# Patch embedding, decayed attention and routed softmax attention over 64 images

A Trainium2 kernel in raw Bass, and a series of changes to it. Each change is traced through the code, then its result is given.

The kernel runs 64 images through a software pipeline written by hand. Each engine walks the same sequence of slots and, in slot n, runs each of its steps on the image that lies a fixed lag behind n: 32 slots are peeled, a loop covers the remaining rounds of 16, and a tail, as long as the engine's largest lag, drains the pipeline. The sync engine loads, shifts, stacks and stores; the tensor engine multiplies into eight PSUM banks; the vector and scalar engines evacuate and normalise; Pool builds weight sets, copies the chosen set and prepares residual rows. Many buffers are rings of 2, 4, 8 or 16 places. Counting semaphores, most of them awaited at values computed from the image number, order producers and consumers across engines.

## The kernel

This version passes the check below. Parts that the changes do not touch are left out, as marked.

~~~python
from contextlib import ExitStack
import concourse.bass as bass
from concourse import mybir
B, C, H, P, D = 64, 3, 196, 14, 128
N = H // P
S = N * N + 1
T = (S + 1) // 2
SP = 2 * T
IN = C * P * P
HEADS, DK = 8, 16
KV = (8, 4, 1)
ROWS = C * P
SHIFTS = 3
STEPS = (P + SHIFTS - 1) // SHIFTS
KROWS = SHIFTS * ROWS
LR, DECAY, EPS = 0.1, 0.9, 1e-05
RING = 16
PEEL = 32
BATCH = 4
SPLIT = 4
BIAS_ROW = SPLIT * DK + 2
CHUNK = 2 * SP
F32 = mybir.dt.float32
F32R = mybir.dt.float32r
I32 = mybir.dt.int32
ALU = mybir.AluOpType
ACT = mybir.ActivationFunctionType
AX = mybir.AxisListType
class Image:
    def __init__(self, round_, ring):
        self.round, self.ring = round_, ring
    @property
    def i(self):
        return self.round * RING + self.ring
    def back(self, lag):
        return Image(self.round + (self.ring - lag) // RING, (self.ring - lag) % RING)
    def exists(self):
        return not isinstance(self.round, int) or 0 <= self.i < B
    def has(self, earlier):
        return not isinstance(self.round, int) or self.i >= earlier
    def use(self, places):
        return self.round * (RING // places) + self.ring // places + 1
def run_slots(engine, slot, lag):
    for n in range(PEEL):
        slot(Image(n // RING, n % RING))
    with engine.Fori(PEEL // RING, B // RING) as turn:
        for u in range(RING):
            slot(Image(turn, u))
    for n in range(B, B + lag):
        slot(Image(n // RING, n % RING))
def two(ap):
    return ap.rearrange("p (t e) -> p t e", t=2)
def column(of):
    return of.rearrange("(d a) -> d a", a=1)
def keys(kt):
    return T if kt == 0 else S - T
SHIFTED, PATCHED, TURNED, ADDED, ROUTED = 2, 3, 4, 5, 9
PROJECTED, STACKED, MAXED, TOPPED, MIXING, ENDING, STORED = 10, 11, 12, 13, 14, 15, 16
IMGS, TURNS = 4, 8
def tower(nc, ins, out):
    with ExitStack() as ctx:
        sb = lambda name, shape, dt=F32: ctx.enter_context(nc.sbuf_tensor(name, shape, dt))
        sem = lambda name: ctx.enter_context(nc.semaphore(name))
        image = ins["x"]
        ident = sb("ident", [128, 128])
        w_rows, w_perm = sb("w_rows", [128, IN]), sb("w_perm", [128, STEPS, 128])
        w_tok = sb("w_tok", [128, STEPS, D])
# ... lines 68 to 119 left out
        ps = ctx.enter_context(nc.psum_tensor("ps", [128, 8, 512], F32))
# ... lines 121 to 155 left out
        IMG_DMAS, SHIFT_DMAS, STACK_DMAS = 16 * C, 16 * (SHIFTS - 1), 16 * SPLIT
        block = ctx.enter_context(nc.Block())
        def batch_of(b):
            return b.round * (RING // BATCH) + b.ring // BATCH + 1
        @block.sync
        def _(sp):
            sp.dma_start(w_rows[:, :], ins["L0_tok_W"]).then_inc(w_rows_in, 16)
            sp.wait_ge(img_padded, IMGS)
            def shift(b):
                place = img[b.ring % IMGS]
                sp.wait_ge(img_in[b.ring % IMGS], IMG_DMAS * b.use(IMGS))
                for g in range(1, SHIFTS):
                    width = N * H - g * STEPS
                    sp.dma_start(place[g::SHIFTS, 0:width],
                                 place[0::SHIFTS, g * STEPS:N * H]).then_inc(img_shifted[b.ring % IMGS], 16)
            def stack_up(b):
                sp.wait_ge(lo_ready, b.i + 1)
                if b.has(4):
                    sp.wait_ge(e_done, 8 * b.i - 24)
                if b.ring < 4 and not b.has(4):
                    sp.wait_ge(stack_set, 4)
                for s, (q_half, k_half) in enumerate(((0, 2), (0, 3), (1, 2), (1, 3))):
                    sp.dma_start(stack[b.ring % 4][s:SPLIT * DK:SPLIT, :, :, :].bitcast(F32),
                                 qk[b.ring % 2][:, q_half:k_half + 1:k_half - q_half, :].bitcast(F32)
                                 ).then_inc(stacked[b.ring % 4], 16)
            def store(b):
                sp.wait_ge(h2_ready, b.i + 1)
                for t in range(2):
                    sp.dma_start(out[bass.ds(b.i, 1), t * T:t * T + keys(t), :].rearrange("a s e -> (a s) e"),
                                 h1[b.ring][0:keys(t), t, :]).then_inc(stored[b.ring], 16)
            def bias_rows(b):
                sp.wait_ge(top_ready, b.i + 1)
                sp.dma_start(stack[b.ring % 4][BIAS_ROW:BIAS_ROW + 2, :, 0, :].bitcast(F32),
                             top_rows[b.ring % 2][:, :].bitcast(F32)).then_inc(top_in[b.ring % 4], 16)
            def load(b):
                if b.has(IMGS):
                    sp.wait_ge(cols_ready, b.i - IMGS + 1)
                for c in range(C):
                    src = image[bass.ds(b.i, 1), c, :, :].rearrange("a (i p) w -> (a p) i w", p=P)
                    r0 = SHIFTS * P * c
                    sp.dma_start(img[b.ring % IMGS][r0:r0 + SHIFTS * P:SHIFTS, 0:N * H].rearrange("p (i w) -> p i w", w=H),
                                 src).then_inc(img_in[b.ring % IMGS], 16)
            def ffn_weights(i):
                set_of = sets[:, i * 4 * D:(i + 1) * 4 * D].rearrange("p (w e) -> p w e", w=4)
                sp.dma_start(raw[i][0][:, :], ins[f"L0_ffn_wq{i}"]).then_inc(ffn_in, 16)
                sp.dma_start(raw[i][1][:, :], ins[f"L0_ffn_wk{i}"]).then_inc(ffn_in, 16)
                v_to = set_of[:, 2, :] if KV[i] == HEADS else raw[i][2][:, :]
                sp.dma_start(v_to, ins[f"L0_ffn_wv{i}"]).then_inc(ffn_in, 16)
                sp.dma_start(set_of[:, 3, :], ins[f"L0_ffn_wo{i}"]).then_inc(ffn_in, 16)
            def routing_weights():
                for to, name in ((r_w1, "r_w1"), (r_w2, "r_w2")):
                    sp.dma_start(to[:, :], ins[f"L0_ffn_{name}"]).then_inc(ffn_in, 16)
                sp.dma_start(r_b1[:, :], column(ins["L0_ffn_r_b1"])).then_inc(ffn_in, 16)
                sp.dma_start(r_b2[:, :], ins["L0_ffn_r_b2"].rearrange("(a k) -> a k", a=1)).then_inc(ffn_in, 16)
            def slot(n):
                plan = [(stack_up, n.back(STACKED)), (store, n.back(STORED)), (bias_rows, n.back(TOPPED)),
                        (shift, n.back(1)), (load, n)]
                for step, b in plan:
                    if b.exists():
                        step(b)
                if isinstance(n.round, int) and 3 <= n.i < 3 + len(KV):
                    ffn_weights(n.i - 3)
                if isinstance(n.round, int) and n.i == 3 + len(KV):
                    routing_weights()
            run_slots(sp, slot, STORED)
            for j in range(RING):
                sp.wait_ge(stored[j], 32 * B // RING)
        @block.gpsimd
        def _(pool):
            nc.gpsimd.memset(ident[:, :], 0.0).then_inc(pool_step, 1)
            nc.gpsimd.iota(steps_i[:, 0:2], pattern=[[T, 2]], base=0, channel_multiplier=1).then_inc(pool_step, 1)
            nc.gpsimd.iota(steps_i[:, 2:3], pattern=[[0, 1]], base=-1, channel_multiplier=-1).then_inc(pool_step, 1)
            nc.gpsimd.memset(decay[:, :], DECAY).then_inc(pool_step, 1)
            nc.gpsimd.memset(causal[:, :], LR).then_inc(pool_step, 1)
            nc.gpsimd.memset(eps[:, :], EPS)
            nc.gpsimd.memset(ones[:, :], 1.0)
            nc.gpsimd.memset(half[:, :], -0.5).then_inc(half_ready, 1)
            pool.wait_ge(pool_step, 5)
            nc.gpsimd.affine_select(out=ident[:, :], in_=ident[:, :], compare_op=ALU.not_equal, fill=1.0, base=0,
                                    pattern=[[-1, 128]], channel_multiplier=1).then_inc(pool_step, 1)
            nc.gpsimd.tensor_copy(steps_f[:, :], steps_i[:, :]).then_inc(pool_step, 1)
            nc.gpsimd.affine_select(out=causal[:, :], in_=causal[:, :], compare_op=ALU.is_ge, fill=0.0,
                                    base=-1, pattern=[[1, SP]], channel_multiplier=-1).then_inc(pool_step, 1)
            pool.wait_ge(pool_step, 8)
            nc.gpsimd.tensor_tensor(powers[:, :], decay[:, :], steps_f[:, :], ALU.pow).then_inc(pool_step, 1)
            pool.wait_ge(half_ready, 1)
            def set_stack_rows():
                pool.wait_ge(pool_step, 9)
                for j in range(4):
                    nc.gpsimd.memset(stack[j][SPLIT * DK:, :, 0, :].bitcast(F32), 0.0)
                    nc.gpsimd.memset(stack[j][SPLIT * DK:, :, 1, :].bitcast(F32), 1.0).then_inc(stack_set, 1)
                pool.wait_ge(stack_set, 4)
            def build_sets():
                pool.wait_ge(ffn_in, 16 * 16)
                for i, n in enumerate(KV):
                    rep = HEADS // n
                    set_of = sets[:, i * 4 * D:(i + 1) * 4 * D].rearrange("p (w e) -> p w e", w=4)
                    nc.gpsimd.tensor_copy(set_of[:, 0, :].rearrange("p (d h) -> p d h", d=DK),
                                          raw[i][0][:, :].rearrange("p (h d) -> p d h", d=DK))
                    for g in range(rep):
                        last = nc.gpsimd.tensor_copy(
                            set_of[:, 1, :].rearrange("p (d r g) -> p d r g", d=DK, g=rep)[:, :, :, g],
                            raw[i][1][:, :].rearrange("p (r d) -> p d r", d=DK))
                        if n == HEADS:
                            continue
                        last = nc.gpsimd.tensor_copy(
                            set_of[:, 2, :].rearrange("p (r g d) -> p r g d", d=DK, g=rep)[:, :, g, :],
                            raw[i][2][:, :].rearrange("p (r d) -> p r d", d=DK))
                last.then_inc(sets_built, 1)
                pool.wait_ge(sets_built, 1)
            def weights_of(b):
                which = pool.value_load(choice[0:1, b.ring:b.ring + 1], min_val=0, max_val=len(KV) - 1)
                return pool.snap(which * 4 * D)
            def copy_qk(b):
                if b.ring % BATCH == 0:
                    pool.wait_ge(chosen_ready, batch_of(b))
                    nc.gpsimd.tensor_tensor(chosen[:, :], is2_1[:, :], not0[:, :], ALU.mult).then_inc(product_ready, 1)
                    pool.wait_ge(half_ready, 1)
                    pool.wait_ge(product_ready, batch_of(b))
                    nc.gpsimd.tensor_copy(choice[:, b.ring:b.ring + BATCH], chosen[:, :]).then_inc(choice_ready, 1)
                    pool.wait_ge(half_ready, 1)
                    pool.wait_ge(choice_ready, batch_of(b))
                first_column = weights_of(b)
                if b.has(2):
                    pool.wait_ge(qk_done, b.i - 1)
                nc.gpsimd.tensor_copy(w_in[b.ring % 2][:, :, :].rearrange("p w e -> p (w e)"),
                                      sets[:, bass.ds(first_column, 2 * D)]).then_inc(w_copied, 1)
            def copy_v(b):
                first_column = weights_of(b)
                if b.has(2):
                    pool.wait_ge(v_done, b.i - 1)
                if b.has(4):
                    pool.wait_ge(fin_done, b.i - 3)
                nc.gpsimd.tensor_copy(wv_in[b.ring % 2][:, :],
                                      sets[:, bass.ds(first_column + 2 * D, D)]).then_inc(wv_copied, 1)
                nc.gpsimd.tensor_copy(wo_in[b.ring % 4][:, :],
                                      sets[:, bass.ds(first_column + 3 * D, D)]).then_inc(wo_copied, 1)
            def spread2(b):
                pool.wait_ge(mv2_done, b.i + 1)
                nc.gpsimd.tensor_tensor(var2[:, :], mv2[:, :, 1], eps[:, :], ALU.add).then_inc(var2_done, 1)
                pool.wait_ge(var2_done, b.i + 1)
                if b.has(1):
                    pool.wait_ge(norm2_done, b.i)
                nc.gpsimd.tensor_tensor(rstd2[:, :], var2[:, :], half[:, :], ALU.pow).then_inc(rstd2_done, 1)
# ... lines 300 to 311 left out
                pool.wait_ge(shift1_done, b.i + 1)
                for t in range(2):
                    last = nc.gpsimd.tensor_scalar(xhat1[b.ring % 2][:, t, :], h0[:, t * D:(t + 1) * D],
                                                   rstd1[:, t:t + 1], shift1[:, t:t + 1], ALU.mult, ALU.add)
                last.then_inc(norm1_done, 1)
            def keep_h0(b):
                pool.wait_ge(attn_in, 16 * 9)
                pool.wait_ge(h0_ready, b.i + 1)
                if b.has(RING):
                    pool.wait_ge(stored[b.ring], 32 * b.round)
                nc.gpsimd.tensor_tensor(h1[b.ring][:, :, :], two(h0[:, :]), bo_rows[:, :, :], ALU.add).then_inc(kept, 1)
            def slot(n):
                plan = [(copy_qk, n.back(PROJECTED)), (copy_v, n.back(TOPPED)), (spread2, n.back(ADDED)),
                        (normalise1, n.back(PATCHED)), (keep_h0, n.back(PATCHED))]
                for step, b in plan:
                    if b.exists():
                        step(b)
                if isinstance(n.round, int) and n.i == ROUTED - 2:
                    build_sets()
            set_stack_rows()
            run_slots(pool, slot, TOPPED)
        @block.tensor
        def _(pe):
            pe.wait_ge(pool_step, 6)
            pe.wait_ge(dve_step, 1)
            for s in range(STEPS):
                last = nc.tensor.transpose(ps[:, s, 0:D], w_perm[:, s, :], ident[:, :])
            last.then_inc(pe_step, 1)
            pe.wait_ge(attn_in, 16 * 9)
# ... lines 341 to 368 left out
            def turn_normed1(b):
                pe.wait_ge(norm1_done, b.i + 1)
                if b.has(1):
                    pe.wait_ge(u_ready, b.i)
                for t in range(2):
                    last = nc.tensor.transpose(ps[:, CY, t * T:(t + 1) * T], xhat1[b.ring % 2][:, t, :], ident[0:T, 0:T])
                last.then_inc(turned1, 1)
            def project_z(b):
                pe.wait_ge(x1t_ready, b.i + 1)
                topped = b.back(TOPPED - TURNED)
                if topped.exists():
                    pe.wait_ge(top_ready, topped.i + 1)
                nc.tensor.matmul(ps[:, CY, 0:SP], w_kq[:, :], x1t[:, :], start=True, stop=True).then_inc(z_done, 1)
            def scores(b):
                pe.wait_ge(z_ready, b.i + 1)
                routing = b.back(ROUTED - TURNED)
                if routing.ring % BATCH == 0 and routing.exists():
                    pe.wait_ge(hid_ready, batch_of(routing))
                nc.tensor.matmul(ps[0:T, CY, 0:SP], zt[:, 0:T], x1t[:, :], start=True, stop=True)
                nc.tensor.matmul(ps[0:T, CY, SP:SP + T], zt[:, T:SP], x1t[:, T:SP],
                                 start=True, stop=True).then_inc(scores_done, 1)
            def weigh(b):
                pe.wait_ge(att_ready, b.i + 1)
                xhat = xhat1[b.ring % 2]
                nc.tensor.matmul(ps[:, CY, 0:T], xhat[:, 0, :], att[:, 0:T], start=True, stop=True)
                nc.tensor.matmul(ps[:, CY, T:SP], xhat[:, 0, :], att[:, T:SP], start=True, stop=False)
                nc.tensor.matmul(ps[:, CY, T:SP], xhat[:, 1, :], att[:, SP:SP + T],
                                 start=False, stop=True).then_inc(u_done, 1)
            def attend_out(b):
                pe.wait_ge(u_ready, b.i + 1)
                ended = b.back(ENDING + 1 - ADDED)
                if ended.exists():
                    pe.wait_ge(h2_ready, ended.i + 1)
                elif b.has(1):
                    pe.wait_ge(x2t_ready, b.i)
                for t in range(2):
                    last = nc.tensor.matmul(ps[0:T, CZ, t * D:(t + 1) * D], ut[:, t * T:(t + 1) * T], w_vo[:, :],
                                            start=True, stop=True)
                last.then_inc(out_done, 1)
            def turn_normed2(b):
                pe.wait_ge(norm2_done, b.i + 1)
                ended = b.back(ENDING - ADDED)
                if ended.exists():
                    pe.wait_ge(mixed_ready, ended.i + 1)
                for t in range(2):
                    last = nc.tensor.transpose(ps[:, CZ, t * T:(t + 1) * T], xhat2[:, t, :], ident[0:T, 0:T])
                last.then_inc(turned2, 1)
            def route_hidden(b):
                pe.wait_ge(x2t_ready, b.i + BATCH)
                ended = b.back(ENDING - ROUTED)
                if ended.exists():
                    pe.wait_ge(mix_ready, ended.i + 1)
                if not b.has(BATCH):
                    pe.wait_ge(w1_ready, 1)
                    pe.wait_ge(ffn_in, 16 * 16)
                nc.tensor.matmul(ps[0:D // 4, MIX, 400:400 + BATCH], r_w1_mean[:, :], sums[:, b.ring % TURNS:b.ring % TURNS + BATCH],
                                 start=True, stop=True).then_inc(hid_done, 1)
            def route_logits(b):
                turned = b.back(TURNED - ROUTED)
                if not turned.exists():
                    pe.wait_ge(hid_ready, batch_of(b))
                for j in range(BATCH):
                    at = 400 + j * len(KV)
                    last = nc.tensor.matmul(ps[0:1, MIX, at:at + len(KV)], hidden[:, j:j + 1], r_w2[:, :],
                                            start=True, stop=True)
                last.then_inc(log_done, 1)
            def project_qk(b):
                pe.wait_ge(w_copied, b.i + 1)
                topped = b.back(TOPPED - PROJECTED)
                if topped.exists():
                    pe.wait_ge(v_ready, topped.i + 1)
                else:
                    pe.wait_ge(h0_ready, b.i + 1 + PROJECTED - PATCHED)
                    if b.has(1):
                        pe.wait_ge(lo_ready, b.i)
                nc.tensor.matmul(ps[:, CX, 0:SP], w_in[b.ring % 2][:, 0, :], x2t[b.ring % TURNS][:, :], start=True, stop=True)
                nc.tensor.matmul(ps[:, CX, SP:2 * SP], w_in[b.ring % 2][:, 1, :], x2t[b.ring % TURNS][:, :],
                                 start=True, stop=True).then_inc(qk_done, 1)
            def project_v(b):
                pe.wait_ge(wv_copied, b.i + 1)
                patched = b.back(PATCHED - TOPPED)
# ... lines 450 to 460 left out
            def max_scores(b, c):
                if c == 0:
                    pe.wait_ge(stacked[b.ring % 4], STACK_DMAS * b.use(4))
                if b.has(1) or c >= 2:
                    pe.wait_ge(m_read, 8 * b.i + c - 1)
# ... lines 466 to 472 left out
            def turn_top(b):
                pe.wait_ge(split_done, b.i + 1)
                if b.has(1):
                    pe.wait_ge(top_ready, b.i)
                added = b.back(ADDED - TOPPED)
                if added.exists():
                    pe.wait_ge(u_ready, added.i + 1)
                for t in range(2):
                    last = nc.tensor.transpose(ps[:, CY, SP + t * T:SP + (t + 1) * T], top_halves[:, t, :], ident[0:T, 0:T])
                last.then_inc(top_turned, 1)
            def key_scores(b, c):
                if c == 0:
                    pe.wait_ge(top_in[b.ring % 4], 16 * b.use(4))
                if b.has(1) or c >= 2:
                    pe.wait_ge(exp_done, 8 * b.i + c - 1)
                kt = (c // 2) % 2
                for j in range(2):
                    h = 4 * (c // 4) + 2 * (c % 2) + j
                    last = nc.tensor.matmul(ps[0:T, E0 + c % 2, j * SP:(j + 1) * SP],
                                            stack[b.ring % 4][:, h, 1, kt * T:(kt + 1) * T],
                                            stack[b.ring % 4][:, h, 0, :], start=True, stop=True)
                last.then_inc(e_done, 1)
            def mix_values(b, g):
                if g == 0:
                    routed = b.back(ROUTED - MIXING)
                    if routed.ring % BATCH == 0 and routed.exists():
                        pe.wait_ge(log_ready, batch_of(routed))
                    pe.wait_ge(v_ready, b.i + 1)
                    if b.has(1):
                        pe.wait_ge(mix_ready, b.i)
                pe.wait_ge(exp_done, 8 * b.i + 4 * g + 4)
                for kt in range(2):
                    for j in range(4):
                        c = 4 * g + 2 * kt + j // 2
                        last = nc.tensor.matmul(ps[32 * j:32 * j + 32, MIX, g * SP:(g + 1) * SP],
                                                v_ones[b.ring % 2][0:keys(kt), kt, 4 * g + j, :],
                                                prob[0:keys(kt), c, (j % 2) * SP:(j % 2 + 1) * SP],
                                                start=(kt == 0), stop=(kt == 1))
                last.then_inc(pv_done, 1)
            def row_mix(b):
                pe.wait_ge(mix_ready, b.i + 1)
                added = b.back(ADDED - ENDING)
                if added.exists():
                    pe.wait_ge(h1_ready, added.i + 1)
                elif b.has(1):
                    pe.wait_ge(h2_ready, b.i)
# ... lines 519 to 523 left out
            def turn_mixed(b):
                pe.wait_ge(mixed_ready, b.i + 1)
                for t in range(2):
                    last = nc.tensor.transpose(ps[:, CZ, SP + t * T:SP + (t + 1) * T], mixed[:, t, :], ident[0:T, 0:T])
                last.then_inc(mixed_turned, 1)
            def project_out(b):
                pe.wait_ge(mixed_t_ready, b.i + 1)
                pe.wait_ge(wo_copied, b.i + 1)
                added = b.back(ADDED - ENDING)
                if added.exists():
                    pe.wait_ge(x2t_ready, added.i + 1)
                for t in range(2):
                    last = nc.tensor.matmul(ps[0:T, CZ, t * D:(t + 1) * D], mixed_t[:, t * T:(t + 1) * T],
                                            wo_in[b.ring % 4][:, :], start=True, stop=True)
                last.then_inc(fin_done, 1)
            def slot(n):
                patched, turned, added = n.back(PATCHED), n.back(TURNED), n.back(ADDED)
                projected, maxed, topped = n.back(PROJECTED), n.back(MAXED), n.back(TOPPED)
                mixing, ending = n.back(MIXING), n.back(ENDING)
                routing = n.back(ROUTED) if n.back(ROUTED).ring % BATCH == 0 else Image(-1, 0)
                plan = [
                    (max_scores, maxed, 0), (key_scores, mixing, 0), (max_scores, maxed, 1), (key_scores, mixing, 1),
                    (attend_out, added), (turn_top, topped), (turn_normed1, turned), (patches, patched, 0),
                    (mix_values, ending, 1),
                    (max_scores, maxed, 2), (key_scores, mixing, 2), (max_scores, maxed, 3), (key_scores, mixing, 3),
                    (patches, patched, 1), (project_z, turned), (row_mix, ending), (route_hidden, routing),
                    (max_scores, maxed, 4), (key_scores, mixing, 4), (max_scores, maxed, 5), (key_scores, mixing, 5),
                    (scores, turned), (route_logits, routing), (project_v, topped), (turn_normed2, added),
                    (turn_mixed, ending), (mix_values, mixing, 0),
                    (max_scores, maxed, 6), (key_scores, mixing, 6), (max_scores, maxed, 7), (key_scores, mixing, 7),
                    (project_qk, projected), (weigh, turned), (project_out, ending),
                ]
                for step, b, *which in plan:
                    if b.exists():
                        step(b, *which)
            run_slots(pe, slot, ENDING)
        @block.vector
        def _(dve):
# ... lines 562 to 574 left out
            last.then_inc(dve_step, 1)
            dve.wait_ge(pool_step, 9)
            nc.vector.tensor_copy(power_wide[:, :, :], powers[:, 0:2].unsqueeze(2).to_broadcast([T, 2, T])).then_inc(dve_step, 1)
            nc.vector.memset(x1t[:, S:SP], 0.0)
# ... lines 579 to 614 left out
            def tokens(b):
                dve.wait_ge(patches_done, b.i + 1)
                if b.has(1):
                    dve.wait_ge(kept, b.i)
                    dve.wait_ge(norm1_done, b.i)
                nc.vector.tensor_tensor(two(h0[:, :]), two(ps[0:T, CX, 0:2 * D]), add_rows[:, :, :],
                                        ALU.add).then_inc(h0_ready, 1)
                dve.wait_ge(h0_ready, b.i + 1)
                for t in range(2):
                    last = nc.vector.bn_stats(stats1[:, t, :], h0[:, t * D:(t + 1) * D])
                last.then_inc(stats1_done, 1)
                dve.wait_ge(add_ready, 1)
                dve.wait_ge(stats1_done, b.i + 1)
                for t in range(2):
                    last = nc.vector.bn_aggr(mv1[:, t, :], stats1[:, t, :])
                last.then_inc(mv1_done, 1)
                if isinstance(b.round, int) and b.i == 4:
                    dve.wait_ge(ffn_in, 16 * 16)
                    nc.vector.tensor_scalar(r_w1_mean[:, :], r_w1[:, :], 1.0 / S, None, ALU.mult).then_inc(w1_ready, 1)
            def mask_scores(b):
                dve.wait_ge(scores_done, b.i + 1)
                if b.has(1):
                    dve.wait_ge(u_done, b.i)
                nc.vector.tensor_tensor(att[:, :], ps[0:T, CY, 0:SP + T], mask[:, :], ALU.mult).then_inc(att_ready, 1)
            def add_attention(b):
                dve.wait_ge(out_done, b.i + 1)
                dve.wait_ge(kept, b.i + 1)
                nc.vector.tensor_tensor(h1[b.ring][:, :, :], two(ps[0:T, CZ, 0:2 * D]), h1[b.ring][:, :, :], ALU.add).then_inc(h1_ready, 1)
                dve.wait_ge(add_ready, 1)
# ... lines 644 to 652 left out
            def normalise2(b):
                dve.wait_ge(rstd2_done, b.i + 1)
                if b.has(1):
                    dve.wait_ge(turned2, b.i)
                for t in range(2):
                    last = nc.vector.tensor_scalar(xhat2[:, t, :], h1[b.ring][:, t, :],
                                                   mv2[:, t, 0:1], rstd2[:, t:t + 1], ALU.subtract, ALU.mult)
                last.then_inc(norm2_done, 1)
            def route_relu(b):
                dve.wait_ge(hid_done, batch_of(b))
                if b.has(BATCH):
                    dve.wait_ge(log_done, batch_of(b) - 1)
                nc.vector.tensor_scalar(hidden[:, :], ps[0:D // 4, MIX, 400:400 + BATCH], r_b1[:, :], 0.0,
                                        ALU.add, ALU.max).then_inc(hid_ready, 1)
            def route_bias(b):
                dve.wait_ge(log_done, batch_of(b))
                if b.has(BATCH):
                    dve.wait_ge(chosen_ready, batch_of(b) - 1)
                nc.vector.tensor_tensor(logits[:, :, :], ps[0:1, MIX, 400:400 + BATCH * len(KV)].rearrange("p (j k) -> p j k", j=BATCH),
                                        r_b2[:, :].unsqueeze(1).to_broadcast([1, BATCH, len(KV)]), ALU.add).then_inc(log_ready, 1)
                dve.wait_ge(log_ready, batch_of(b))
                nc.vector.tensor_reduce(best[:, :], logits[:, :, :], AX.X, ALU.max).then_inc(best_ready, 1)
                dve.wait_ge(best_ready, batch_of(b))
                nc.vector.tensor_tensor(less[:, :, :], logits[:, :, :], best[:, :].unsqueeze(2).to_broadcast([1, BATCH, len(KV)]),
                                        ALU.subtract).then_inc(less_done, 1)
            def choose(b):
# ... lines 679 to 692 left out
                if b.has(BATCH):
                    dve.wait_ge(choice_ready, batch_of(b) - 1)
                nc.vector.tensor_scalar(is2_1[:, :], is2[:, :], 1.0, None, ALU.add).then_inc(chosen_ready, 1)
            def maximum(b, c):
                dve.wait_ge(m_done, 8 * b.i + c + 1)
                if c == 0 and b.has(1):
                    dve.wait_ge(split_done, b.i)
                columns = ps[0:T, M0 + c % 2, 0:CHUNK].rearrange("p (h s) -> p h s", h=2)[:, :, 0:S]
                nc.vector.tensor_reduce(top[:, c // 4, 2 * (c % 4):2 * (c % 4) + 2], columns, AX.X, ALU.max,
                                        negate=True).then_inc(m_read, 1)
            def low_halves(b):
                dve.wait_ge(hi_ready, b.i + 1)
                nc.vector.tensor_tensor(qk[b.ring % 2][:, 1::2, :], two(ps[:, CX, 0:2 * SP]),
                                        qk[b.ring % 2][:, 0::2, :].bitcast(F32), ALU.subtract).then_inc(lo_ready, 1)
            def split_top(b):
                dve.wait_ge(m_read, 8 * b.i + 8)
                if b.has(1):
                    dve.wait_ge(top_turned, b.i)
                nc.vector.tensor_copy(top_halves[:, :, 0:HEADS].bitcast(F32R), top[:, :, :]).then_inc(split_hi, 1)
                dve.wait_ge(split_hi, b.i + 1)
                nc.vector.tensor_tensor(top_halves[:, :, HEADS:2 * HEADS], top[:, :, :], top_halves[:, :, 0:HEADS],
                                        ALU.subtract).then_inc(split_done, 1)
            def normalise(b):
                dve.wait_ge(mix_rowed, b.i + 1)
                view = ps[0:T, CZ, :].rearrange("p (x c) -> p x c", c=2 * DK)
                nc.vector.reciprocal(rsum[:, :], view[:, :, DK]).then_inc(rsum_done, 1)
                dve.wait_ge(rsum_done, b.i + 1)
                if b.has(1):
                    dve.wait_ge(mixed_turned, b.i)
                nc.vector.tensor_tensor(mixed[:, :, :].rearrange("p t (x c) -> p (t x) c", c=DK), view[:, :, 0:DK],
                                        rsum[:, :].unsqueeze(2).to_broadcast([T, 16, DK]),
                                        ALU.mult).then_inc(mixed_ready, 1)
            def finish(b):
                dve.wait_ge(fin_done, b.i + 1)
                nc.vector.tensor_tensor(h1[b.ring][:, :, :], two(ps[0:T, CZ, 0:2 * D]), h1[b.ring][:, :, :], ALU.add).then_inc(h2_ready, 1)
            def slot(n):
                patched, turned, added = n.back(PATCHED), n.back(TURNED), n.back(ADDED)
                projected, maxed, ending = n.back(PROJECTED), n.back(MAXED), n.back(ENDING)
                routing = n.back(ROUTED) if n.back(ROUTED).ring % BATCH == 0 else Image(-1, 0)
                choosing = n.back(ROUTED + 1) if n.back(ROUTED + 1).ring % BATCH == 0 else Image(-1, 0)
                plan = [(choose, choosing), (maximum, maxed, 0), (maximum, maxed, 1), (add_attention, added),
                        (maximum, maxed, 2), (maximum, maxed, 3), (normalise2, added), (tokens, patched),
                        (normalise, ending), (route_relu, routing), (maximum, maxed, 4), (maximum, maxed, 5),
                        (route_bias, routing), (mask_scores, turned), (maximum, maxed, 6), (maximum, maxed, 7),
                        (split_top, maxed), (finish, ending), (low_halves, projected)]
                for step, b, *which in plan:
                    if b.exists():
                        step(b, *which)
            run_slots(dve, slot, ENDING)
        @block.scalar
        def _(act):
            for to, name in ((w_raw[0], "Wq"), (w_raw[1], "Wk"), (w_raw[2], "Wv"), (wo_attn, "Wo")):
                act.dma_start(to[:, :], ins[f"L0_attn_{name}"]).then_inc(attn_in, 16)
            for to, name in zip(b_raw, ("bq", "bk", "bv")):
                act.dma_start(to[:, :], column(ins[f"L0_attn_{name}"])).then_inc(attn_in, 16)
            for t in range(2):
                act.dma_start(bo_rows[:, t, :], ins["L0_attn_bo"].partition_broadcast(T)).then_inc(attn_in, 16)
            act.dma_start(pos_rows[:, 0, :], ins["L0_tok_pos"][0:T, :]).then_inc(tok_in, 16)
            act.dma_start(pos_rows[0:S - T, 1, :], ins["L0_tok_pos"][T:S, :]).then_inc(tok_in, 16)
            act.dma_start(plus_rows[0:1, 0, :], ins["L0_tok_token"]).then_inc(tok_in, 16)
            act.dma_start(plus_rows[1:T, 0, :], ins["L0_tok_b"].partition_broadcast(T - 1)).then_inc(tok_in, 16)
            act.dma_start(plus_rows[0:S - T, 1, :], ins["L0_tok_b"].partition_broadcast(S - T)).then_inc(tok_in, 16)
            act.wait_ge(pe_step, 1)
            nc.scalar.activation(w_tok[:, :, :], ps[:, 0:STEPS, 0:D], ACT.Copy).then_inc(w_tok_ready, 1)
            act.wait_ge(pe_step, 4)
            nc.scalar.activation(w_kq[:, :], ps[:, CZ, 0:D], ACT.Copy)
            nc.scalar.activation(w_vo[:, :], ps[:, CZ, D:2 * D], ACT.Copy).then_inc(w_vo_ready, 1)
            act.wait_ge(x_pads_ready, 1)
            act.wait_ge(cols_padded, 2)
            act.wait_ge(ones_set, 1)
            def patch_columns(b, part):
                if part == 0:
                    act.wait_ge(img_in[b.ring % IMGS], IMG_DMAS * b.use(IMGS))
                    act.wait_ge(img_shifted[b.ring % IMGS], SHIFT_DMAS * b.use(IMGS))
                    if b.has(2):
                        act.wait_ge(patches_done, b.i - 1)
                first, end = ((0, 3), (3, STEPS))[part]
# ... lines 770 to 774 left out
            def keep_x1t(b):
                act.wait_ge(turned1, b.i + 1)
                if b.has(1):
                    act.wait_ge(scores_done, b.i)
                nc.scalar.activation(x1t[:, 0:S], ps[:, CY, 0:S], ACT.Copy).then_inc(x1t_ready, 1)
            def keep_z(b):
                act.wait_ge(z_done, b.i + 1)
                if b.has(1):
                    act.wait_ge(scores_done, b.i)
                nc.scalar.activation(zt[:, :], ps[:, CY, 0:SP], ACT.Copy).then_inc(z_ready, 1)
            def keep_u(b):
                act.wait_ge(u_done, b.i + 1)
                if b.has(1):
                    act.wait_ge(out_done, b.i)
                nc.scalar.activation(ut[:, :], ps[:, CY, 0:SP], ACT.Copy).then_inc(u_ready, 1)
            def keep_x2t(b):
                act.wait_ge(turned2, b.i + 1)
                if b.has(TURNS):
                    act.wait_ge(v_done, b.i - TURNS + 1)
                nc.scalar.activation(x2t[b.ring % TURNS][:, 0:S], ps[:, CZ, 0:S], ACT.Copy,
                                     accum_out=sums[:, b.ring % TURNS:b.ring % TURNS + 1]).then_inc(x2t_ready, 1)
            def route_exp(b):
                act.wait_ge(less_done, batch_of(b))
                nc.scalar.activation(e[:, :, :], less[:, :, :], ACT.Exp).then_inc(e_ready, 1)
            def high_halves(b):
                act.wait_ge(qk_done, b.i + 1)
                if b.has(2):
                    act.wait_ge(stacked[(b.ring - 2) % 4], STACK_DMAS * b.back(2).use(4))
                nc.scalar.activation(qk[b.ring % 2][:, 0::2, :], two(ps[:, CX, 0:2 * SP]), ACT.Copy).then_inc(hi_ready, 1)
            def exponent(b, c):
                act.wait_ge(e_done, 8 * b.i + c + 1)
                if b.has(1):
                    act.wait_ge(pv_done, 2 * b.i - (1 if c < 4 else 0))
                nc.scalar.activation(prob[:, c, :], ps[0:T, E0 + c % 2, 0:CHUNK], ACT.Exp,
                                     scale=DK ** -0.5).then_inc(exp_done, 1)
            def top_row(b):
                act.wait_ge(top_turned, b.i + 1)
                if b.has(2):
                    act.wait_ge(top_in[(b.ring - 2) % 4], 16 * b.back(2).use(4))
                nc.scalar.activation(top_rows[b.ring % 2][:, :], ps[0:2 * HEADS, CY, SP:2 * SP], ACT.Copy).then_inc(top_ready, 1)
            def keep_v(b):
                act.wait_ge(v_done, b.i + 1)
                if b.has(2):
                    act.wait_ge(pv_done, 2 * (b.i - 1))
                nc.scalar.activation(v_ones[b.ring % 2][:, :, :, 0:DK],
                                     ps[0:T, CX, 0:2 * D].rearrange("p (t h d) -> p t h d", t=2, d=DK),
                                     ACT.Copy).then_inc(v_ready, 1)
            def keep_mix(b):
                act.wait_ge(pv_done, 2 * (b.i + 1))
                if b.has(1):
                    act.wait_ge(mix_rowed, b.i)
                nc.scalar.activation(mix[:, :, :].rearrange("p g s -> p (g s)"), ps[:, MIX, 0:2 * SP],
                                     ACT.Copy).then_inc(mix_ready, 1)
            def keep_mixed_t(b):
                act.wait_ge(mixed_turned, b.i + 1)
                if b.has(1):
                    act.wait_ge(fin_done, b.i)
                nc.scalar.activation(mixed_t[:, :], ps[:, CZ, SP:2 * SP], ACT.Copy).then_inc(mixed_t_ready, 1)
            def slot(n):
                shifted, turned, added = n.back(SHIFTED), n.back(TURNED), n.back(ADDED)
                projected, topped, mixing, ending = n.back(PROJECTED), n.back(TOPPED), n.back(MIXING), n.back(ENDING)
                routing = n.back(ROUTED) if n.back(ROUTED).ring % BATCH == 0 else Image(-1, 0)
                plan = [(exponent, mixing, 0), (exponent, mixing, 1), (keep_x1t, turned), (top_row, topped),
                        (keep_mix, ending),
                        (exponent, mixing, 2), (exponent, mixing, 3), (keep_z, turned), (patch_columns, shifted, 0),
                        (exponent, mixing, 4), (exponent, mixing, 5), (keep_v, topped), (keep_mixed_t, ending),
                        (keep_x2t, added),
                        (exponent, mixing, 6), (exponent, mixing, 7), (route_exp, routing), (high_halves, projected),
                        (keep_u, turned), (patch_columns, shifted, 1)]
                for step, b, *which in plan:
                    if b.exists():
                        step(b, *which)
            run_slots(act, slot, ENDING)
def build(nc, ins, out):
    tower(nc, ins, out)
INPUTS = ["x", "L0_tok_W", "L0_tok_b", "L0_tok_token", "L0_tok_pos",
# ... lines 851 to 855 left out
def kernel(**inputs):
# ... lines 857 to 861 left out
    for name in INPUTS:
        a = np.ascontiguousarray(inputs[name])
        arrays[f"in_{name}"] = a
        ins[name] = nc.dram_tensor(f"in_{name}", a.shape, mybir.dt.from_np(a.dtype), kind="ExternalInput").ap()
    out = nc.dram_tensor("out", (B, S, D), F32, kind="ExternalOutput").ap()
# ... lines 867 to 869 left out
~~~

## The check

Each version is built for the chip and then run in the instruction-level simulator with its race detector on. The run must end, and the outputs must be finite and agree with the reference within bounds. A version can fail by a data race (a PSUM bank conflict among them), a semaphore race, a deadlock, NaN or inf, wrong values, a read of memory that it has not written, or a refusal by the build. The simulator fills memory that was never written with NaN and refuses most reads of bytes that still belong to an earlier tile.

## Change 1, to the kernel above

~~~diff
--- before.py
+++ after.py
@@ -728,8 +728,8 @@
             def slot(n):
                 patched, turned, added = n.back(PATCHED), n.back(TURNED), n.back(ADDED)
                 projected, maxed, ending = n.back(PROJECTED), n.back(MAXED), n.back(ENDING)
-                routing = n.back(ROUTED) if n.back(ROUTED).ring % BATCH == 0 else Image(-1, 0)
-                choosing = n.back(ROUTED + 1) if n.back(ROUTED + 1).ring % BATCH == 0 else Image(-1, 0)
+                routing = n.back(ROUTED) if n.ring % BATCH == 0 else Image(-1, 0)
+                choosing = n.back(ROUTED + 1) if n.ring % BATCH == 1 else Image(-1, 0)
                 plan = [(choose, choosing), (maximum, maxed, 0), (maximum, maxed, 1), (add_attention, added),
                         (maximum, maxed, 2), (maximum, maxed, 3), (normalise2, added), (tokens, patched),
                         (normalise, ending), (route_relu, routing), (maximum, maxed, 4), (maximum, maxed, 5),
@@ -757,6 +757,17 @@
             act.wait_ge(pe_step, 4)
             nc.scalar.activation(w_kq[:, :], ps[:, CZ, 0:D], ACT.Copy)
             nc.scalar.activation(w_vo[:, :], ps[:, CZ, D:2 * D], ACT.Copy).then_inc(w_vo_ready, 1)
+            for to, name in ((r_w1, "r_w1"), (r_w2, "r_w2")):
+                act.dma_start(to[:, :], ins[f"L0_ffn_{name}"]).then_inc(ffn_in, 16)
+            act.dma_start(r_b1[:, :], column(ins["L0_ffn_r_b1"])).then_inc(ffn_in, 16)
+            act.dma_start(r_b2[:, :], ins["L0_ffn_r_b2"].rearrange("(a k) -> a k", a=1)).then_inc(ffn_in, 16)
+            for i in range(len(KV)):
+                set_of = sets[:, i * 4 * D:(i + 1) * 4 * D].rearrange("p (w e) -> p w e", w=4)
+                act.dma_start(raw[i][0][:, :], ins[f"L0_ffn_wq{i}"]).then_inc(ffn_in, 16)
+                act.dma_start(raw[i][1][:, :], ins[f"L0_ffn_wk{i}"]).then_inc(ffn_in, 16)
+                v_to = set_of[:, 2, :] if KV[i] == HEADS else raw[i][2][:, :]
+                act.dma_start(v_to, ins[f"L0_ffn_wv{i}"]).then_inc(ffn_in, 16)
+                act.dma_start(set_of[:, 3, :], ins[f"L0_ffn_wo{i}"]).then_inc(ffn_in, 16)
             act.wait_ge(x_pads_ready, 1)
             act.wait_ge(cols_padded, 2)
             act.wait_ge(ones_set, 1)
@@ -833,7 +844,7 @@
             def slot(n):
                 shifted, turned, added = n.back(SHIFTED), n.back(TURNED), n.back(ADDED)
                 projected, topped, mixing, ending = n.back(PROJECTED), n.back(TOPPED), n.back(MIXING), n.back(ENDING)
-                routing = n.back(ROUTED) if n.back(ROUTED).ring % BATCH == 0 else Image(-1, 0)
+                routing = n.back(ROUTED) if n.ring % BATCH == 0 else Image(-1, 0)
                 plan = [(exponent, mixing, 0), (exponent, mixing, 1), (keep_x1t, turned), (top_row, topped),
                         (keep_mix, ending),
                         (exponent, mixing, 2), (exponent, mixing, 3), (keep_z, turned), (patch_columns, shifted, 0),
~~~

The change gates `routing` and `choosing` on the vector engine, and `routing` on the scalar engine, by `n.ring` instead of the routed image's ring, and adds scalar-queue loads of the FFN and routing weights. Two things are to be checked: whether `hid_ready` can reach the count that `scores` awaits before `route_relu` needs later tensor-engine work, and whether `ffn_in` at `16 * 16` implies every weight has landed.

With `ROUTED` 9 the tensor engine runs `route_hidden` for image 0 in slot 9, and `scores` for image 5 in that slot waits `hid_ready` at 1. The vector engine now takes `routing` where `n.ring % BATCH == 0`: slot 8 gives no image and slot 12 gives image 3. Its slot 9 holds `mask_scores`, which needs that very `scores`, so the two engines wait on each other.

The scalar queue now loads `raw[0][0]` ahead of its slots. The sync engine still loads it in slot 3 through `ffn_weights(0)`, having waited only on `img_padded` and `img_in`. The Trainium skill (DMA: Bandwidth & Descriptors) lets only a completion semaphore order two DMAs, and no `ffn_in` wait stands between these. This is a data race on `raw[0][0]`. It is met first, because the sync engine loads image 5 only after slot 3.

The copies carry equal bytes, but that does not order them. Also, 32 loads add 512, so `16 * 16` can be reached while a weight is missing.

Verdict: it fails with a data race.

Result: the version failed with a data race.

~~~text
RaceCondition: Single-core race (core 0)
WRITE(raw0q) without proper synchronization with prior op WRITE(raw0q) that updates ffn_in to 80, but this WRITE only waited on ffn_in >= 0. Both are SDMA packets (numbered per (queue, engine) ring, over the whole run, in the order their producers registered them): prior is packets on HWDGE queue of Activation (qActDynamicHW) engines 0,1,2,3,4,5,6,7,8,9,10,11,12,13,14,15 (#18 on engine 0); current is packets on HWDGE queue of SP (qSPDynamicHW) engines 0,1,2,3,4,5,6,7,8,9,10,11,12,13,14,15 (#19 on engine 0): different DMA queues, and nothing but a waited semaphore orders packets across queues.  [cut]
[cut]
~~~

## Change 2, to the kernel above

~~~diff
--- before.py
+++ after.py
@@ -195,28 +195,12 @@
                     r0 = SHIFTS * P * c
                     sp.dma_start(img[b.ring % IMGS][r0:r0 + SHIFTS * P:SHIFTS, 0:N * H].rearrange("p (i w) -> p i w", w=H),
                                  src).then_inc(img_in[b.ring % IMGS], 16)
-            def ffn_weights(i):
-                set_of = sets[:, i * 4 * D:(i + 1) * 4 * D].rearrange("p (w e) -> p w e", w=4)
-                sp.dma_start(raw[i][0][:, :], ins[f"L0_ffn_wq{i}"]).then_inc(ffn_in, 16)
-                sp.dma_start(raw[i][1][:, :], ins[f"L0_ffn_wk{i}"]).then_inc(ffn_in, 16)
-                v_to = set_of[:, 2, :] if KV[i] == HEADS else raw[i][2][:, :]
-                sp.dma_start(v_to, ins[f"L0_ffn_wv{i}"]).then_inc(ffn_in, 16)
-                sp.dma_start(set_of[:, 3, :], ins[f"L0_ffn_wo{i}"]).then_inc(ffn_in, 16)
-            def routing_weights():
-                for to, name in ((r_w1, "r_w1"), (r_w2, "r_w2")):
-                    sp.dma_start(to[:, :], ins[f"L0_ffn_{name}"]).then_inc(ffn_in, 16)
-                sp.dma_start(r_b1[:, :], column(ins["L0_ffn_r_b1"])).then_inc(ffn_in, 16)
-                sp.dma_start(r_b2[:, :], ins["L0_ffn_r_b2"].rearrange("(a k) -> a k", a=1)).then_inc(ffn_in, 16)
             def slot(n):
-                plan = [(stack_up, n.back(STACKED)), (store, n.back(STORED)), (bias_rows, n.back(TOPPED)),
-                        (shift, n.back(1)), (load, n)]
+                plan = [(shift, n.back(SHIFTED)), (stack_up, n.back(STACKED)), (store, n.back(STORED)),
+                        (bias_rows, n.back(TOPPED)), (load, n)]
                 for step, b in plan:
                     if b.exists():
                         step(b)
-                if isinstance(n.round, int) and 3 <= n.i < 3 + len(KV):
-                    ffn_weights(n.i - 3)
-                if isinstance(n.round, int) and n.i == 3 + len(KV):
-                    routing_weights()
             run_slots(sp, slot, STORED)
             for j in range(RING):
                 sp.wait_ge(stored[j], 32 * B // RING)
@@ -240,7 +224,7 @@
             nc.gpsimd.tensor_tensor(powers[:, :], decay[:, :], steps_f[:, :], ALU.pow).then_inc(pool_step, 1)
             pool.wait_ge(half_ready, 1)
             def set_stack_rows():
-                pool.wait_ge(pool_step, 9)
+                pool.wait_ge(kept, 1)
                 for j in range(4):
                     nc.gpsimd.memset(stack[j][SPLIT * DK:, :, 0, :].bitcast(F32), 0.0)
                     nc.gpsimd.memset(stack[j][SPLIT * DK:, :, 1, :].bitcast(F32), 1.0).then_inc(stack_set, 1)
@@ -326,9 +310,10 @@
                 for step, b in plan:
                     if b.exists():
                         step(b)
-                if isinstance(n.round, int) and n.i == ROUTED - 2:
+                if isinstance(n.round, int) and n.i == PATCHED:
+                    set_stack_rows()
+                if isinstance(n.round, int) and n.i == TURNED:
                     build_sets()
-            set_stack_rows()
             run_slots(pool, slot, TOPPED)
         @block.tensor
         def _(pe):
@@ -628,7 +613,7 @@
                 for t in range(2):
                     last = nc.vector.bn_aggr(mv1[:, t, :], stats1[:, t, :])
                 last.then_inc(mv1_done, 1)
-                if isinstance(b.round, int) and b.i == 4:
+                if not b.has(1):
                     dve.wait_ge(ffn_in, 16 * 16)
                     nc.vector.tensor_scalar(r_w1_mean[:, :], r_w1[:, :], 1.0 / S, None, ALU.mult).then_inc(w1_ready, 1)
             def mask_scores(b):
@@ -757,6 +742,17 @@
             act.wait_ge(pe_step, 4)
             nc.scalar.activation(w_kq[:, :], ps[:, CZ, 0:D], ACT.Copy)
             nc.scalar.activation(w_vo[:, :], ps[:, CZ, D:2 * D], ACT.Copy).then_inc(w_vo_ready, 1)
+            for to, name in ((r_w1, "r_w1"), (r_w2, "r_w2")):
+                act.dma_start(to[:, :], ins[f"L0_ffn_{name}"]).then_inc(ffn_in, 16)
+            act.dma_start(r_b1[:, :], column(ins["L0_ffn_r_b1"])).then_inc(ffn_in, 16)
+            act.dma_start(r_b2[:, :], ins["L0_ffn_r_b2"].rearrange("(a k) -> a k", a=1)).then_inc(ffn_in, 16)
+            for i in range(len(KV)):
+                set_of = sets[:, i * 4 * D:(i + 1) * 4 * D].rearrange("p (w e) -> p w e", w=4)
+                act.dma_start(raw[i][0][:, :], ins[f"L0_ffn_wq{i}"]).then_inc(ffn_in, 16)
+                act.dma_start(raw[i][1][:, :], ins[f"L0_ffn_wk{i}"]).then_inc(ffn_in, 16)
+                v_to = set_of[:, 2, :] if KV[i] == HEADS else raw[i][2][:, :]
+                act.dma_start(v_to, ins[f"L0_ffn_wv{i}"]).then_inc(ffn_in, 16)
+                act.dma_start(set_of[:, 3, :], ins[f"L0_ffn_wo{i}"]).then_inc(ffn_in, 16)
             act.wait_ge(x_pads_ready, 1)
             act.wait_ge(cols_padded, 2)
             act.wait_ge(ones_set, 1)
~~~

The change moves the weight loads to the scalar queue ahead of its slots, issues `shift` first at lag `SHIFTED`, and moves `set_stack_rows`, `build_sets` and the `r_w1_mean` scaling. Two things are to be checked: whether `load` and `patch_columns` can both advance with `shift` a slot later, and whether `stack_set` and `ffn_in` reach their awaited counts without needing an engine that waits on them.

`load(n)` waits `cols_ready` at n - 3, the count for image n - 4, whose `shift` was issued in sync slot n - 2. `patch_columns` for image n - 2 stands in scalar slot n and waits for `shift(n - 2)`, now the first step of sync slot n. Before it the sync engine awaits `lo_ready` of image n - 12, `e_done` of n - 16, `h2_ready` of n - 17, `top_ready` of n - 14 and `cols_ready` of n - 5, all made in slots up to n - 1. Both steps advance.

The scalar engine issues 4 + 12 weight loads before its slots, so `ffn_in` reaches 256; the vector engine awaits it in slot 3 and Pool in slot 4. `kept` at 1 comes from `keep_h0` of image 0, earlier in Pool slot 3, and needs `h0_ready`, raised ahead of the vector `ffn_in` wait. `stack_up` awaits `stack_set` in slot 11.

The Trainium skill (GPSIMD Engine Reference) says that consecutive Pool instructions are no barrier between cores; the `kept` wait holds the memsets until `keep_h0`, just before them, completes.

Verdict: it passes the check.

Result: the version passed the check.

## Change 3, on top of change 2

~~~diff
--- before.py
+++ after.py
@@ -613,7 +613,7 @@
                 for t in range(2):
                     last = nc.vector.bn_aggr(mv1[:, t, :], stats1[:, t, :])
                 last.then_inc(mv1_done, 1)
-                if not b.has(1):
+                if isinstance(b.round, int) and b.i == 4:
                     dve.wait_ge(ffn_in, 16 * 16)
                     nc.vector.tensor_scalar(r_w1_mean[:, :], r_w1[:, :], 1.0 / S, None, ALU.mult).then_inc(w1_ready, 1)
             def mask_scores(b):
~~~

The change moves the `ffn_in` wait and the scaling into `r_w1_mean` within `tokens` from the first image to image 4. Two things are to be checked: whether `w1_ready` is raised before the first `route_hidden` must have it, without a circular wait, and whether the vector engine still waits on `ffn_in` before `route_relu` and `route_bias` read `r_b1` and `r_b2`.

`tokens` runs at lag `PATCHED` 3, so image 4 falls in vector slot 7, a peeled slot with an integer round. The branch is taken once and raises `w1_ready` to 1. `route_hidden` awaits it for image 0, in tensor slot 9. To reach that branch the vector engine needs tensor work of slots up to 7, such as `patches_done` at 5, and Pool counts made in slots up to 7, such as `kept` at 4 and `rstd2_done` at 3. Pool's own stop in slot 4, `build_sets`, needs nothing from another engine but `ffn_in`, and the scalar engine issues those sixteen loads before its first slot. Nothing in that chain waits on `w1_ready`, so there is no circle.

The first `route_relu` and `route_bias` handle image 0 at lag 9, in vector slot 9. The vector engine has by then passed its `ffn_in` wait at `16 * 16` in slot 7. Sixteen loads of 16 make exactly 256, so that count means all have landed, `r_b1` and `r_b2` among them. The tensor engine reads `r_w2` behind its own `ffn_in` wait in `route_hidden`.

Verdict: it passes the check.

Result: the version passed the check.

## Change 4, on top of change 2

~~~diff
--- before.py
+++ after.py
@@ -15,7 +15,6 @@
 KROWS = SHIFTS * ROWS
 LR, DECAY, EPS = 0.1, 0.9, 1e-05
 RING = 16
-PEEL = 32
 BATCH = 4
 SPLIT = 4
 BIAS_ROW = SPLIT * DK + 2
@@ -41,9 +40,9 @@
     def use(self, places):
         return self.round * (RING // places) + self.ring // places + 1
 def run_slots(engine, slot, lag):
-    for n in range(PEEL):
+    for n in range(RING):
         slot(Image(n // RING, n % RING))
-    with engine.Fori(PEEL // RING, B // RING) as turn:
+    with engine.Fori(1, B // RING) as turn:
         for u in range(RING):
             slot(Image(turn, u))
     for n in range(B, B + lag):
@@ -54,8 +53,8 @@
     return of.rearrange("(d a) -> d a", a=1)
 def keys(kt):
     return T if kt == 0 else S - T
-SHIFTED, PATCHED, TURNED, ADDED, ROUTED = 2, 3, 4, 5, 9
-PROJECTED, STACKED, MAXED, TOPPED, MIXING, ENDING, STORED = 10, 11, 12, 13, 14, 15, 16
+SHIFTED, PATCHED, TURNED, ADDED, ROUTED = 1, 2, 3, 4, 8
+PROJECTED, STACKED, MAXED, TOPPED, MIXING, ENDING, STORED = 9, 10, 11, 12, 13, 14, 15
 IMGS, TURNS = 4, 8
 def tower(nc, ins, out):
     with ExitStack() as ctx:
@@ -224,7 +223,7 @@
             nc.gpsimd.tensor_tensor(powers[:, :], decay[:, :], steps_f[:, :], ALU.pow).then_inc(pool_step, 1)
             pool.wait_ge(half_ready, 1)
             def set_stack_rows():
-                pool.wait_ge(kept, 1)
+                pool.wait_ge(pool_step, 9)
                 for j in range(4):
                     nc.gpsimd.memset(stack[j][SPLIT * DK:, :, 0, :].bitcast(F32), 0.0)
                     nc.gpsimd.memset(stack[j][SPLIT * DK:, :, 1, :].bitcast(F32), 1.0).then_inc(stack_set, 1)
@@ -310,10 +309,9 @@
                 for step, b in plan:
                     if b.exists():
                         step(b)
-                if isinstance(n.round, int) and n.i == PATCHED:
-                    set_stack_rows()
-                if isinstance(n.round, int) and n.i == TURNED:
+                if isinstance(n.round, int) and n.i == ROUTED - 2:
                     build_sets()
+            set_stack_rows()
             run_slots(pool, slot, TOPPED)
         @block.tensor
         def _(pe):
@@ -480,7 +478,7 @@
             def mix_values(b, g):
                 if g == 0:
                     routed = b.back(ROUTED - MIXING)
-                    if routed.ring % BATCH == 0 and routed.exists():
+                    if b.ring % BATCH == (RING - MIXING) % BATCH and routed.exists():
                         pe.wait_ge(log_ready, batch_of(routed))
                     pe.wait_ge(v_ready, b.i + 1)
                     if b.has(1):
@@ -525,7 +523,7 @@
                 patched, turned, added = n.back(PATCHED), n.back(TURNED), n.back(ADDED)
                 projected, maxed, topped = n.back(PROJECTED), n.back(MAXED), n.back(TOPPED)
                 mixing, ending = n.back(MIXING), n.back(ENDING)
-                routing = n.back(ROUTED) if n.back(ROUTED).ring % BATCH == 0 else Image(-1, 0)
+                routing = n.back(ROUTED) if n.ring % BATCH == 0 else Image(-1, 0)
                 plan = [
                     (max_scores, maxed, 0), (key_scores, mixing, 0), (max_scores, maxed, 1), (key_scores, mixing, 1),
                     (attend_out, added), (turn_top, topped), (turn_normed1, turned), (patches, patched, 0),
@@ -713,8 +711,8 @@
             def slot(n):
                 patched, turned, added = n.back(PATCHED), n.back(TURNED), n.back(ADDED)
                 projected, maxed, ending = n.back(PROJECTED), n.back(MAXED), n.back(ENDING)
-                routing = n.back(ROUTED) if n.back(ROUTED).ring % BATCH == 0 else Image(-1, 0)
-                choosing = n.back(ROUTED + 1) if n.back(ROUTED + 1).ring % BATCH == 0 else Image(-1, 0)
+                routing = n.back(ROUTED) if n.ring % BATCH == 0 else Image(-1, 0)
+                choosing = n.back(ROUTED + 1) if n.ring % BATCH == 1 else Image(-1, 0)
                 plan = [(choose, choosing), (maximum, maxed, 0), (maximum, maxed, 1), (add_attention, added),
                         (maximum, maxed, 2), (maximum, maxed, 3), (normalise2, added), (tokens, patched),
                         (normalise, ending), (route_relu, routing), (maximum, maxed, 4), (maximum, maxed, 5),
@@ -829,7 +827,7 @@
             def slot(n):
                 shifted, turned, added = n.back(SHIFTED), n.back(TURNED), n.back(ADDED)
                 projected, topped, mixing, ending = n.back(PROJECTED), n.back(TOPPED), n.back(MIXING), n.back(ENDING)
-                routing = n.back(ROUTED) if n.back(ROUTED).ring % BATCH == 0 else Image(-1, 0)
+                routing = n.back(ROUTED) if n.ring % BATCH == 0 else Image(-1, 0)
                 plan = [(exponent, mixing, 0), (exponent, mixing, 1), (keep_x1t, turned), (top_row, topped),
                         (keep_mix, ending),
                         (exponent, mixing, 2), (exponent, mixing, 3), (keep_z, turned), (patch_columns, shifted, 0),
~~~

The change peels one round instead of two, shortens every stage lag by one, rewrites the routing gates in terms of the slot's ring, and moves `set_stack_rows` and `build_sets`. Two things are to be checked: whether every `has` and `exists` taken as true at `turn` 1 gives a wait that is valid there, and whether the rewritten gates select the same batch-starting images on all engines.

The largest lag is now `STORED` 15, below `RING`, so the oldest image at `turn` 1 is image 1 and every `exists` there is true. The steps that take `has` as true begin later: `ENDING` at image 2 and `MIXING` at 3 with `has(1)`; `TOPPED` at 4, where `copy_v` takes `has(4)` and waits `fin_done` at 1; `STACKED` at 6 with `has(4)`; `PROJECTED` at 7 with `has(2)`; `ADDED` at 12 with `has(TURNS)`. `keep_h0` takes `has(RING)` for images 14 and 15, but their `b.round` is 0, so it waits `stored` at 0. All these waits are valid.

`ROUTED` 8 is a multiple of `BATCH`, so `n.ring % BATCH == 0` selects images 0, 4, 8 in slots 8, 12, 16 on all three engines. `choosing`, at lag 9, needs remainder 1: slot 9, where `copy_qk` awaits it. In `mix_values`, `routed` is image b + 5, a batch start when `b.ring % BATCH` is 3, and (16 - 13) % 4 is 3.

`set_stack_rows` waits `pool_step` at 9, all raised earlier by Pool; `build_sets` in slot 6 precedes `copy_qk` in slot 9.

Verdict: it passes the check.

Result: the version passed the check.

## Change 5, on top of change 4

~~~diff
--- before.py
+++ after.py
@@ -223,7 +223,7 @@
             nc.gpsimd.tensor_tensor(powers[:, :], decay[:, :], steps_f[:, :], ALU.pow).then_inc(pool_step, 1)
             pool.wait_ge(half_ready, 1)
             def set_stack_rows():
-                pool.wait_ge(pool_step, 9)
+                pool.wait_ge(kept, 1)
                 for j in range(4):
                     nc.gpsimd.memset(stack[j][SPLIT * DK:, :, 0, :].bitcast(F32), 0.0)
                     nc.gpsimd.memset(stack[j][SPLIT * DK:, :, 1, :].bitcast(F32), 1.0).then_inc(stack_set, 1)
@@ -301,7 +301,7 @@
                 pool.wait_ge(attn_in, 16 * 9)
                 pool.wait_ge(h0_ready, b.i + 1)
                 if b.has(RING):
-                    pool.wait_ge(stored[b.ring], 32 * b.round)
+                    pool.wait_ge(stored[b.ring % 4], 32 * b.back(RING).use(4))
                 nc.gpsimd.tensor_tensor(h1[b.ring][:, :, :], two(h0[:, :]), bo_rows[:, :, :], ALU.add).then_inc(kept, 1)
             def slot(n):
                 plan = [(copy_qk, n.back(PROJECTED)), (copy_v, n.back(TOPPED)), (spread2, n.back(ADDED)),
@@ -309,9 +309,10 @@
                 for step, b in plan:
                     if b.exists():
                         step(b)
-                if isinstance(n.round, int) and n.i == ROUTED - 2:
+                if isinstance(n.round, int) and n.i == PATCHED:
+                    set_stack_rows()
+                if isinstance(n.round, int) and n.i == TURNED:
                     build_sets()
-            set_stack_rows()
             run_slots(pool, slot, TOPPED)
         @block.tensor
         def _(pe):
~~~

The change moves `set_stack_rows` and `build_sets` into early Pool slots and makes `keep_h0` wait on `stored[b.ring % 4]` with a count from `use(4)`. Two things are to be checked: whether the `stored` semaphore and count awaited in `keep_h0` match what `store` increments by then, and whether the `stack` rows are set before `stack_up` and `bias_rows` proceed.

`store` adds 32 to `stored[b.ring]`, one of sixteen semaphores, so each is raised once in 16 images. `keep_h0` awaits `stored[b.ring % 4]` with a count that supposes four semaphores. Images 14 and 15 await 0. Images 16 to 19 await 32 on `stored[0]` to `stored[3]`, which the stores of images 0 to 3 give. Image 20 has ring 4, so it awaits `stored[0]` at 32 * 2 = 64. Image 0 gave 32, and the next 32 come from `store` of image 16, in sync slot 31.

Pool therefore stops in slot 22, before `spread2` of image 19 in slot 23. The vector engine stops in slot 23 at `normalise2` of image 19, ahead of `low_halves` of image 14, which ends that slot. The sync engine stops in slot 24, where `stack_up` of image 14 awaits that `lo_ready`, seven slots short of the store. The circle is closed: a deadlock.

The `stack` rows are in order: Pool sets them in slot 2, and `stack_up` awaits `stack_set` at 4 in sync slot 10, ahead of `bias_rows` in slot 12.

Verdict: it deadlocks.

Result: the version deadlocked.

~~~text
DeadlockException: Deadlock detected!
simulate(): machine quiescent with 6 timeline(s) still parked — deadlock:
  Core 0: PL waits for SP, SP waits for DVE, DVE waits for PL.
  The program has branches, so an instruction said to be still to come may never run.
  Core 0: PL is stuck at I-2302 (TensorTensor, kernel.py:305): stored0 (Sem181) is 32 and must be >= 64. SP I-955 (DMACopy, kernel.py:183) would add 16, but comes 135 instructions after I-13239, where SP is stuck; 1 more instruction would add to it.
  Core 0: SP is stuck at I-13239 (FusedRegOps, just before kernel.py:177): lo_ready (Sem199) is 14 and must be >= 15. DVE I-8998 (TensorTensor, kernel.py:689) adds 1 on each pass of its loop, and DVE is stuck in that loop at I-9586; 24 more instructions would add to it.
[cut]
~~~

## Change 6, on top of change 4

~~~diff
--- before.py
+++ after.py
@@ -223,7 +223,7 @@
             nc.gpsimd.tensor_tensor(powers[:, :], decay[:, :], steps_f[:, :], ALU.pow).then_inc(pool_step, 1)
             pool.wait_ge(half_ready, 1)
             def set_stack_rows():
-                pool.wait_ge(pool_step, 9)
+                pool.wait_ge(kept, 1)
                 for j in range(4):
                     nc.gpsimd.memset(stack[j][SPLIT * DK:, :, 0, :].bitcast(F32), 0.0)
                     nc.gpsimd.memset(stack[j][SPLIT * DK:, :, 1, :].bitcast(F32), 1.0).then_inc(stack_set, 1)
@@ -309,9 +309,10 @@
                 for step, b in plan:
                     if b.exists():
                         step(b)
-                if isinstance(n.round, int) and n.i == ROUTED - 2:
+                if isinstance(n.round, int) and n.i == PATCHED:
+                    set_stack_rows()
+                if isinstance(n.round, int) and n.i == TURNED:
                     build_sets()
-            set_stack_rows()
             run_slots(pool, slot, TOPPED)
         @block.tensor
         def _(pe):
@@ -407,9 +408,8 @@
                 nc.tensor.matmul(ps[0:D // 4, MIX, 400:400 + BATCH], r_w1_mean[:, :], sums[:, b.ring % TURNS:b.ring % TURNS + BATCH],
                                  start=True, stop=True).then_inc(hid_done, 1)
             def route_logits(b):
-                turned = b.back(TURNED - ROUTED)
-                if not turned.exists():
-                    pe.wait_ge(hid_ready, batch_of(b))
+                pe.wait_ge(w1_ready, 1)
+                pe.wait_ge(hid_ready, batch_of(b))
                 for j in range(BATCH):
                     at = 400 + j * len(KV)
                     last = nc.tensor.matmul(ps[0:1, MIX, at:at + len(KV)], hidden[:, j:j + 1], r_w2[:, :],
@@ -531,7 +531,7 @@
                     (max_scores, maxed, 2), (key_scores, mixing, 2), (max_scores, maxed, 3), (key_scores, mixing, 3),
                     (patches, patched, 1), (project_z, turned), (row_mix, ending), (route_hidden, routing),
                     (max_scores, maxed, 4), (key_scores, mixing, 4), (max_scores, maxed, 5), (key_scores, mixing, 5),
-                    (scores, turned), (route_logits, routing), (project_v, topped), (turn_normed2, added),
+                    (route_logits, routing), (scores, turned), (project_v, topped), (turn_normed2, added),
                     (turn_mixed, ending), (mix_values, mixing, 0),
                     (max_scores, maxed, 6), (key_scores, mixing, 6), (max_scores, maxed, 7), (key_scores, mixing, 7),
                     (project_qk, projected), (weigh, turned), (project_out, ending),
~~~

The change moves `set_stack_rows` and `build_sets` into early Pool slots, places `route_logits` before `scores`, and makes it always wait on `w1_ready` and `hid_ready`. Two things are to be checked: whether `route_relu` can raise `hid_ready` without tensor-engine work placed after `route_logits`, and whether `stack_set` and `sets_built` are reached before the steps that depend on them, with no circular wait.

`route_relu` waits `hid_done`, raised by `route_hidden`, and the previous batch's `log_done`. Ahead of it in the vector slot stand `maximum` 0 to 3, `add_attention`, `normalise2`, `tokens` and `normalise`. Their tensor producers, `max_scores` 0 to 3, `attend_out`, `patches` and `row_mix`, all precede `route_logits` in the tensor plan. `max_scores` 5, also ahead of `route_logits`, needs `m_read` through `maximum` 3 only, and `key_scores` 5 needs `exp_done` through `exponent` 3. So `hid_ready` rises with nothing owed by `scores` or later work. `w1_ready` comes from `tokens` of image 0 in slot 2, well before slot 8.

`set_stack_rows` follows `keep_h0` of image 0 in Pool slot 2, which raises `kept` to 1; that needs `attn_in` at 144 from nine scalar loads, and `h0_ready`, which `tokens` raises before its `ffn_in` wait. `stack_up` first awaits `stack_set` in sync slot 10. `build_sets` in Pool slot 3 needs `ffn_in` at 256, supplied by sixteen loads issued ahead of the scalar slots, and ends before `copy_qk` in slot 9. None of these counts needs a later Pool step.

Verdict: it passes the check.

Result: the version passed the check.

## Change 7, to the kernel above

~~~diff
--- before.py
+++ after.py
@@ -240,7 +240,7 @@
             nc.gpsimd.tensor_tensor(powers[:, :], decay[:, :], steps_f[:, :], ALU.pow).then_inc(pool_step, 1)
             pool.wait_ge(half_ready, 1)
             def set_stack_rows():
-                pool.wait_ge(pool_step, 9)
+                pool.wait_ge(kept, 1)
                 for j in range(4):
                     nc.gpsimd.memset(stack[j][SPLIT * DK:, :, 0, :].bitcast(F32), 0.0)
                     nc.gpsimd.memset(stack[j][SPLIT * DK:, :, 1, :].bitcast(F32), 1.0).then_inc(stack_set, 1)
@@ -326,9 +326,10 @@
                 for step, b in plan:
                     if b.exists():
                         step(b)
-                if isinstance(n.round, int) and n.i == ROUTED - 2:
+                if isinstance(n.round, int) and n.i == PATCHED:
+                    set_stack_rows()
+                if isinstance(n.round, int) and n.i == TURNED:
                     build_sets()
-            set_stack_rows()
             run_slots(pool, slot, TOPPED)
         @block.tensor
         def _(pe):
~~~

The change runs `set_stack_rows` in Pool slot `PATCHED` behind a wait on `kept`, and `build_sets` in slot `TURNED` instead of `ROUTED - 2`. Two things are to be checked: whether the sync engine can issue all the loads counted by `ffn_in` while Pool waits in `build_sets`, and whether `stack_set` reaches 4 before the first `stack_up` and `bias_rows` need those rows.

The sync engine issues the weight loads in slots 3 to 6, the last four after `load(6)`, which waits `cols_ready` at 3, the count for image 2. `patch_columns` of image 2 stands in scalar slot 4, and `shift(2)` was issued in sync slot 3. Ahead of its second part come `keep_x1t`, `keep_z` and `keep_u` of image 0. These need `turn_normed1`, hence `norm1_done` at 1, and `mask_scores` of image 0. The vector engine reaches that step past `tokens` of image 1, which waits `kept` and `norm1_done` at 1. Pool raised both in slot 3, before stopping at the end of slot 4 in `build_sets`. So scalar slot 4 completes, the sync engine passes `load(6)`, and `ffn_in` reaches 256. The vector engine's own `ffn_in` wait is only in slot 7.

`kept` at 1 comes from `keep_h0` of image 0, a step of the same Pool slot 3 ahead of `set_stack_rows`. The memsets raise `stack_set` to 4 in that slot, while `stack_up` first awaits it in sync slot 11 and `bias_rows` follows in slot 13.

Verdict: it passes the check.

Result: the version passed the check.

## Change 8, on top of change 4

~~~diff
--- before.py
+++ after.py
@@ -223,7 +223,7 @@
             nc.gpsimd.tensor_tensor(powers[:, :], decay[:, :], steps_f[:, :], ALU.pow).then_inc(pool_step, 1)
             pool.wait_ge(half_ready, 1)
             def set_stack_rows():
-                pool.wait_ge(pool_step, 9)
+                pool.wait_ge(kept, 1)
                 for j in range(4):
                     nc.gpsimd.memset(stack[j][SPLIT * DK:, :, 0, :].bitcast(F32), 0.0)
                     nc.gpsimd.memset(stack[j][SPLIT * DK:, :, 1, :].bitcast(F32), 1.0).then_inc(stack_set, 1)
@@ -309,9 +309,10 @@
                 for step, b in plan:
                     if b.exists():
                         step(b)
-                if isinstance(n.round, int) and n.i == ROUTED - 2:
+                if isinstance(n.round, int) and n.i == PATCHED:
+                    set_stack_rows()
+                if isinstance(n.round, int) and n.i == TURNED:
                     build_sets()
-            set_stack_rows()
             run_slots(pool, slot, TOPPED)
         @block.tensor
         def _(pe):
~~~

The change runs `set_stack_rows` in Pool slot `PATCHED` behind a wait on `kept`, and `build_sets` in slot `TURNED`, instead of before the slots and in slot `ROUTED - 2`. Two things are to be checked: whether the `stack` memsets are ordered before `bias_rows` writes and `key_scores` reads those rows, and whether `ffn_in` can reach `16 * 16` while Pool waits in `build_sets`.

The memsets write each `stack[j]` from partition 64 up; `bias_rows` writes partitions 66 and 67. Pool reaches `set_stack_rows` in slot 2, after `keep_h0` of image 0 in that slot, whose completion raises `kept` to 1, so the wait is met by earlier Pool work. Four increments bring `stack_set` to 4. The sync engine awaits that 4 in `stack_up` of image 0, slot 10, and issues its first `bias_rows` in slot 12, behind that wait. `key_scores` waits `top_in`, which the `bias_rows` transfer raises. The order is memset, row write, read.

`build_sets` holds Pool in slot 3 until `ffn_in` is 256. The scalar engine issues sixteen loads of 16 before its first slot, and none of its slot steps waits on `ffn_in`, `stack_set` or `sets_built`. `pool_step` still reaches 9 ahead of Pool's slots, so the waits at 6 and 9 on the tensor and vector engines do not depend on the moved calls. `ffn_in` arrives without any step of Pool's slots, and `build_sets` ends before `copy_qk` reads `sets` in slot 9.

Verdict: it passes the check.

Result: the version passed the check.
